# A change to a kernel

A Trainium2 kernel in raw Bass. Each change is traced through the code before it is run; then its result is given, and at the end why.

## The inputs

From the reference program:

~~~python
kernel_name = 'mk_adaln_d2_jaxref_r8_89d2e4'
~~~

The reference program's inputs, by name, type and shape:

~~~text
L0_attn_inputs: float32 [1, 2048, 128]
L0_attn_WQ: float32 [128, 128]
L0_attn_WK: float32 [128, 128]
L0_attn_WV: float32 [128, 128]
L0_ffn_Wr: float32 [128, 16]
L0_ffn_br: float32 [16]
L0_ffn_W1: float32 [16, 128, 512]
L0_ffn_b1: float32 [16, 512]
L0_ffn_W2: float32 [16, 512, 128]
L0_ffn_b2: float32 [16, 128]
L0_c: float32 [1, 128]
L0_wmod: float32 [128, 768]
L1_attn_W_qkvb: float32 [3088, 128]
L1_attn_W_o: float32 [128, 1024]
L1_attn_ln_g: float32 [128]
L1_attn_ln_b: float32 [128]
L1_ffn_gate_w: float32 [128, 16]
L1_ffn_gate_b: float32 [16]
L1_ffn_w1: float32 [16, 128, 176]
L1_ffn_b1: float32 [16, 176]
L1_ffn_w3: float32 [16, 128, 176]
L1_ffn_b3: float32 [16, 176]
L1_ffn_w2: float32 [16, 176, 128]
L1_ffn_b2: float32 [16, 128]
L1_ffn_sw1: float32 [128, 352]
L1_ffn_sb1: float32 [352]
L1_ffn_sw3: float32 [128, 352]
L1_ffn_sb3: float32 [352]
L1_ffn_sw2: float32 [352, 128]
L1_ffn_sb2: float32 [128]
L1_c: float32 [1, 128]
L1_wmod: float32 [128, 768]
~~~

## The kernel

This version passes the check below. Parts that the changes do not touch are left out, as marked.

~~~python
import functools
from contextlib import ExitStack
import concourse.bass as bass
from concourse import mybir
ALU = mybir.AluOpType
ACT = mybir.ActivationFunctionType
AX_X = mybir.AxisListType.X
F32 = mybir.dt.float32
BF16 = mybir.dt.bfloat16
I32 = mybir.dt.int32
U32 = mybir.dt.uint32
P = 128
# ... lines 13 to 17 left out
def settle(eng, passed):
    eng.sem_inc(passed, 1)
# ... lines 20 to 34 left out
def run_unrolled(n, ring, work, steps=None):
# ... lines 36 to 54 left out
def run_slots(eng, n, ring, work, look_up=None):
# ... lines 56 to 66 left out
def build(nc, x, WQ, WK, WV, Wr0, br0, W1, b1, W2, b2, c01, wmod0, wmod1,
          WqkvbT, WoT, ln_g, ln_b, Wr1, br1, w1, b1e, w3, b3e, w2, b2e,
          sw1, sb1, sw3, sb3, sw2, sb2, out):
    T, D = x.shape
    NT = T // P
# ... lines 72 to 83 left out
    PADT = T + 2 * BAND
    TOPK = 2
    NX = 16
    SLOTS = TOPK * T // P + E - 1
    REGION = T + P
# ... lines 89 to 92 left out
    assert D == P and T % (2 * P) == 0 and SLOTS <= P
    xs = [nc.dram_tensor(f"sorted_tokens_{l}", [ROWS, RW], F32, kind="Internal").ap() for l in range(2)]
    ys = [nc.dram_tensor(f"results_{l}", [TOPK * T, D], F32, kind="Internal").ap() for l in range(2)]
    with ExitStack() as ctx:
# ... lines 97 to 119 left out
        rows0 = late[:, 0:NT * TOPK * RW].rearrange("p (t k w) -> p t k w", t=NT, k=TOPK)
# ... lines 121 to 128 left out
        before = sb("before", [P, P], BF16)
        ones = sb("ones", [P, P], BF16)
        zeros = sb("zeros", [P, RW])
        result_row = sb("result_row", [P, NT, TOPK], I32)
# ... lines 133 to 136 left out
        real_tiles = sb("real_tiles", [1, 1], I32)
# ... lines 138 to 141 left out
        gates = sb("gates", [P, NT, TOPK])
# ... lines 143 to 148 left out
        rows_all = sb("rows", [P, NR * TOPK * RW])
        rows = rows_all[:, :].rearrange("p (b k w) -> p b k w", b=NR, k=TOPK)
# ... lines 151 to 188 left out
        xg = [work[:, RW * b:RW * b + RW] for b in range(NX)]
        yo = [work[:, 4736 + D * b:4736 + D * b + D] for b in range(NX)]
# ... lines 191 to 201 left out
        passed = sem("passed")
# ... lines 203 to 222 left out
        def ln_stats(dve, n, src, t, b):
            settle(dve, passed)
            dve.bn_stats(n["stats"][:, b % 2, :], src).then_inc(n["moments"], 1)
        def ln_moments(dve, n, t, b):
            dve.wait_ge(n["moments"], 2 * t + 1)
            settle(dve, passed)
# ... lines 229 to 252 left out
        def router(layer, ln, scale_shift, logits_ps, rank_ps, xT_ps):
            n = f"router{layer}_"
            kept = NT // 2 if layer else 2
            return {
# ... lines 257 to 269 left out
                "at": sb(n + "at", [P, NT // 2, 4], I32),
# ... lines 271 to 307 left out
        def pick_parts(dve, r):
            def add_bias(t, h, g, k):
                dve.wait_ge(r["logits"], t + 1)
                c = g if r["layer"] else h
                dve.tensor_tensor(r["lg"][:, c, :, :], r["logits_ps"],
                                  brB[:, r["layer"], :].unsqueeze(1).to_broadcast([P, 2, E]),
                                  ALU.add).then_inc(r["picked"], 1)
            def largest(t, h, g, k):
                dve.wait_ge(r["picked"], k + 1)
                settle(dve, passed)
# ... lines 318 to 320 left out
            def indices(t, h, g, k):
# ... lines 322 to 324 left out
                settle(dve, passed)
# ... lines 326 to 334 left out
            def one_hot(t, h, g, k):
                dve.wait_ge(r["picked"], k + 5)
                dve.tensor_tensor(r["hot"][:, h, :, :, :],
                                  expert_id[:, :].unsqueeze(1).unsqueeze(1).to_broadcast([P, 2, TOPK, E]),
                                  r["ti"][:, h, :, 0:TOPK].unsqueeze(3).to_broadcast([P, 2, TOPK, E]),
                                  ALU.is_equal).then_inc(r["picked"], 1)
            def both(t, h, g, k):
                dve.wait_ge(r["picked"], k + PICK[r["layer"]] - 1)
                after(dve, r["rank"], g - 1)
                dve.tensor_tensor(r["pick"][:, h, :, :], r["hot"][:, h, :, 0, :], r["hot"][:, h, :, 1, :],
                                  ALU.add).then_inc(r["picked"], 1)
# ... lines 346 to 373 left out
        def place_parts(dve, r):
            def by_expert(t, h, g, k):
                dve.wait_ge(r["rank"], g + 1)
                dve.tensor_tensor(r["rk"][:, h, :, :], r["rank_ps"],
                                  region_at[:, :].unsqueeze(1).to_broadcast([P, 2, E]),
                                  ALU.add).then_inc(r["placed"], 1)
                dve.tensor_tensor(macc[:, r["layer"], :, :], macc[:, r["layer"], :, :], r["pick"][:, h, :, :],
                                  ALU.add).then_inc(r["placed"], 1)
# ... lines 382 to 392 left out
            def summed(t, h, g, k):
                dve.wait_ge(r["placed"], k + 3)
                dve.reduce_max(r["at"][:, g, :],
# ... lines 396 to 408 left out
        def pool_double(pool, r, t, b):
            pool.wait_ge(r["ln"]["normed"], t + 1)
            settle(pool, passed)
            a = t % NR
            pool.tensor_copy(rows[:, a, 1, 0:D], rows[:, a, 0, 0:D]).then_inc(r["doubled"], 1)
            pool.tensor_copy(rows[:, a, :, D:D + 1].rearrange("p k a -> p (k a)").bitcast(I32),
                             result_row[:, bass.ds(t, 1), :].rearrange("p a k -> p (a k)")).then_inc(r["doubled"], 1)
# ... lines 416 to 421 left out
        router0 = router(0, ln2, (mcol[:, 0, 2:3], mcol[:, 0, 3:4]), *small,
# ... lines 423 to 430 left out
        routers = [router0, router1]
# ... lines 432 to 444 left out
        t_real = sem("t_real_slots")
        d_free = sem("d_work_free")
        z_sent = sem("zero_rows_sent")
        e_x = [sem(f"e_x{b}") for b in range(NX)]
        e_y = [sem(f"e_y{b}") for b in range(NX)]
        e_yb = sem("e_biased_result")
        e_xT, e_xTc, e_h, e_hb, e_hT, e_hTc, e_o, e_yo = (
            sem("e_xT"), sem("e_xTc"), sem("e_hidden"), sem("e_hb"), sem("e_hT"), sem("e_hTc"),
            sem("e_out"), sem("e_yo"))
# ... lines 454 to 468 left out
        def zero_rows(eng, engine, l, first, count):
            eng.wait_ge(t_counted, l + 1)
            for a in range(first, first + count, 8):
                n = table(engine, counts, 0, T)(a, 8)
                for i in range(8):
                    eng.dma_start(xs[l][bass.ds(n[i] + (a + i) * REGION, P), :], zeros[:, :]).then_inc(z_sent, 16)
        def table(engine, entries, at, top):
            def look_up(t, count):
                _, values = nc.values_load_multi_w_load_instructions(
                    entries[0:1, bass.ds(t + at, count)], engines=[engine], min_val=0, max_val=top,
                    skip_runtime_bounds_check_because="experts are made with a minimum against E - 1, rows and "
                                                      "counts come from the counts of at most T tokens")
                return values
            return look_up
        def uses(b):
            return len(range(b, SLOTS, NX))
        def hidden_half(b, c):
            return bank[:, 1 + 2 * (2 * c // C0) + b % 2, (c % (C0 // 2)) * P:(c % (C0 // 2) + 1) * P]
        def landed(l, t):
            return 32 * (t // NX) if l == 0 else 32 * uses(t % NX) + 16 * (t // NX)
        def moved(l, t):
            return 16 * (l * uses(t % NX) + t // NX)
        def all_row(ap, n):
            return ap.rearrange("(a n) -> a n", a=1).to_broadcast([P, n])
        def xt(t):
            return xres[:, bass.ds(t * D, D)]
        block = ctx.enter_context(nc.Block())
        @block.sync
        def _(sp):
# ... lines 498 to 526 left out
            for l in range(2):
                zero_rows(sp, mybir.EngineType.SP, l, 0, (E // 2, E)[l])
                sp.wait_ge(t_ready, l + 1)
                def rows_written():
                    sp.wait_ge(z_sent, 32 + 16 * E * (l + 1))
                    if l == 0:
                        for h in range(2):
                            sp.wait_ge(router0["sent"][h], SENT0)
# ... lines 535 to 537 left out
                def load(t, b, q, row):
                    if l or t >= NX:
                        after(sp, e_xT, l * SLOTS + t - NX + 1)
                        settle(sp, passed)
                        after(sp, e_y[b], moved(l, t))
                        settle(sp, passed)
                    sp.dma_start(xg[b], xs[l][bass.ds(row, P), :]).then_inc(e_x[b], 16)
                def load_expert(t):
# ... lines 546 to 548 left out
                    sp.dma_start(w1r[t % NW].rearrange("p (a h) -> p a h", a=1),
                                 W1[bass.ds(e, 1), :, :].rearrange("e d h -> d e h")).then_inc(e_x[t % NX], 16)
                place = table(mybir.EngineType.SP, tbl, 0, ROWS - P)
                if l == 0:
# ... lines 553 to 556 left out
                    for s in range(SLOTS + NW):
                        if s < SLOTS:
                            load(s, s % NX, s // NX, place(s, 1)[0])
# ... lines 560 to 564 left out
                else:
                    rows_written()
                    run_slots(sp, SLOTS, NX, [(0, None), (0, load)], place)
                def wait_real_results():
                    sp.wait_ge(t_real, l + 1)
                    n = sp.value_load(real_tiles[0:1, 0:1], min_val=NT * TOPK, max_val=SLOTS)
                    for b in range(NX):
                        sp.wait_ge(e_y[b], (n + (NX - 1 - b)) // NX * 16 + 16 * l * uses(b))
                        settle(sp, passed)
                def weights1(t, b, q):
                    e = bass.ds(t, 1)
# ... lines 576 to 585 left out
                def results(t, b, q):
                    if b % 2:
                        return
                    if not (isinstance(t, int) and t < 4):
                        sp.wait_ge(d_x, 2 * (t - 2))
                        settle(sp, passed)
                    to = yg_first[:, 2 * D * b:2 * D * (b + 2)] if t < 4 else big[:, ob + 2 * D * b:ob + 2 * D * (b + 2)]
                    sp.dma_start(to.rearrange("p (a e) -> p a e", a=2), pair_rows(0, t)).then_inc(d_g[b // 2], 16)
                def pair_rows(l, t):
                    return (ys[l].rearrange("(n k) d -> n (k d)", k=TOPK)[bass.ds(t * P, 2 * P), :]
                            .rearrange("(a p) e -> p a e", a=2))
                wait_real_results()
                if l == 0:
                    results(0, 0, 0)
                    results(2, 2, 0)
                    for b in range(NX):
                        sp.wait_ge(e_y[b], 16 * uses(b))
                    settle(sp, d_free)
                    sp.wait_ge(e_o, SLOTS)
                    sp.wait_ge(e_yo, SLOTS)
# ... lines 606 to 614 left out
                    for h in range(NT // 2):
                        sp.wait_ge(g_x, 2 * h + 2)
                        sp.dma_start(out[2 * h * P:2 * (h + 1) * P, :].rearrange("(a p) d -> p a d", a=2),
                                     xres[:, 2 * h * D:2 * (h + 1) * D].rearrange("p (a d) -> p a d", a=2)
                                     ).then_inc(g_st, 16)
            sp.wait_ge(g_st, 16 * (NT // 2))
            for b in range(NX):
                sp.wait_ge(e_y[b], 32 * uses(b))
        @block.gpsimd
        def _(pool):
            pool.memset(zeros[:, :], 0.0)
            pool.memset(eps[:, :], EPS)
            pool.memset(ones[:, :], 1.0)
            pool.memset(macc[:, :, :, :], 0.0)
            pool.memset(hT[:, 0:BAND], 0.0)
            pool.memset(hT[:, BAND + T:PADT], 0.0)
            pool.memset(kT[:, 0:BAND], 0.0)
            pool.memset(kT[:, BAND + T:PADT], 0.0)
            pool.memset(rows_all[:, :], 0.0)
            pool.memset(sm[:, :, WIN:WIN + 2], 0.0)
            pool.memset(pr[:, :, WIN + 1:2 * P], 0.0)
            pool.memset(work[:, 6020:6144], 0.0)
            pool.iota(result_row[:, :, :], [[TOPK * P, NT], [1, TOPK]], base=0, channel_multiplier=TOPK)
            pool.memset(ident[:, :], 0.0)
            pool.memset(band[:, :], 1.0)
            pool.memset(before[:, :], 1.0)
            pool.memset(upto[:, :], 1.0)
            pool.iota(expert_id[:, :], [[1, E]], base=0, channel_multiplier=0, allow_small_or_imprecise_dtypes=True)
            pool.iota(region_at[:, :], [[REGION, E]], base=0, channel_multiplier=0, allow_small_or_imprecise_dtypes=True)
            pool.iota(slot_id[:, :], [[0, 1]], base=0, channel_multiplier=1,
                      allow_small_or_imprecise_dtypes=True).then_inc(s_consts, 1)
            pool.wait_ge(s_consts, 1)
            pool.affine_select(out=ident[:, :], in_=ident[:, :], compare_op=ALU.not_equal, fill=1.0, base=0,
                               pattern=[[1, P]], channel_multiplier=-1)
            pool.affine_select(out=band[:, :], in_=band[:, :], compare_op=ALU.is_ge, fill=0.0, base=0,
                               pattern=[[1, WIN]], channel_multiplier=-1)
            pool.memset(zeros[:, D:D + 1].bitcast(I32), NOWHERE)
            pool.affine_select(out=before[:, :], in_=before[:, :], compare_op=ALU.is_ge, fill=0.0, base=-1,
                               pattern=[[1, P]], channel_multiplier=-1)
            pool.affine_select(out=upto[:, :], in_=upto[:, :], compare_op=ALU.is_ge, fill=0.0, base=0,
                               pattern=[[1, E]], channel_multiplier=-1).then_inc(s_consts, 1)
            pool.wait_ge(s_consts, 2)
            pool.affine_select(out=band[:, :], in_=band[:, :], compare_op=ALU.is_ge, fill=0.0, base=2 * BAND - 1,
                               pattern=[[-1, WIN]], channel_multiplier=1).then_inc(s_consts, 1)
            def ends_ready(half):
                pool.memset(ends_of[half][0:2 * BAND, :, D:D + 1], 1.0).then_inc(a_tail, 1)
            def tails(g):
                pool.wait_ge(a_v, g + 2)
                pool.tensor_copy(ends_of[g // 2][0:2 * BAND, 4 * (g % 2):4 * (g % 2) + 4, 0:D],
                                 V[0:2 * BAND, 4 * g + 1:4 * g + 5, 0:D]).then_inc(a_tail, 1)
            pool.memset(V[:, :, D:D + 1], 1.0).then_inc(a_tail, 1)
            pool.tensor_copy(rows0[:, :, :, D:D + 1].rearrange("p t k a -> p (t k a)").bitcast(I32),
                             result_row[:, :, :].rearrange("p t k -> p (t k)")).then_inc(a_tail, 1)
            ends_ready(0)
            tails(0)
            def send0(t, b, q):
                if b % 2 == 0:
                    return
                g = t // 2
                pool.wait_ge(ln2["normed"], t + 1)
                pool.wait_ge(router0["placed"], RANK * (g + 1))
                pool.wait_ge(router0["gated"], GATE * (g + 1))
                for i in range(2):
                    for k in range(TOPK):
                        c = 2 * i + k
                        pool.indirect_dma_start(xs[0], bass.IndirectOffsetOnAxis(router0["at"][:, g, c:c + 1], 0),
                                                rows0[:, t - 1 + i, k, :], None).then_inc(router0["sent"][b // 2], 16)
            tails(1)
            tails(2)
            ends_ready(1)
            send0(1, 1, 0)
            send0(3, 3, 0)
            tails(3)
            for t in range(5, NT, 2):
                send0(t, t % 4, t // 4)
            def scatter_results(l):
                def stage(t, b, q, e):
                    pool.wait_ge(e_yo, l * SLOTS + t + 1)
                    pool.indirect_dma_start(ys[l], bass.IndirectOffsetOnAxis(xg[b][:, D:D + 1].bitcast(I32), 0),
                                            yo[b], None,
# ... lines 695 to 700 stand in the diff
                    after(pool, d_x, 2 * t + k)
                    y = yg_first[:, 2 * D * b:2 * D * (b + 1)] if t < 4 else yg[b]
                    pool.tensor_tensor(xt(t), xt(t), y[:, k * D:(k + 1) * D], ALU.add).then_inc(d_x, 1)
            def product(t, b, q):
                pool.wait_ge(d_f, 2 * t + 2)
                f = ef[b % 2]
                pool.tensor_tensor(rf[b % 2][:, 0:HD], f[:, 0:HD], f[:, HD:2 * HD], ALU.mult).then_inc(d_qk, 1)
            def residual(t, b, q):
                pool.wait_ge(ln4["normed"], t + 1)
                pool.tensor_tensor(ya[b], ln4["xn"][b], lnG[:, 0, :], ALU.mult).then_inc(d_y, 1)
                pool.wait_ge(d_y, 3 * t + 1)
                pool.tensor_tensor(ya[b], ya[b], lnG[:, 1, :], ALU.add).then_inc(d_y, 1)
                pool.wait_ge(d_y, 3 * t + 2)
                pool.tensor_tensor(xt(t), xt(t), ya[b], ALU.add).then_inc(d_y, 1)
            def double1(t, b, q):
                pool_double(pool, router1, t, b)
            def send1(i):
                def stage(t, b, q):
                    if b % 2 == 0:
                        return
                    g = t // 2
                    pool.wait_ge(router1["placed"], RANK * (g + 1))
                    pool.wait_ge(router1["doubled"], 2 * (t + i) if i else 2 * t)
                    for k in range(TOPK):
                        c = 2 * i + k
                        pool.indirect_dma_start(xs[1], bass.IndirectOffsetOnAxis(router1["at"][:, g, c:c + 1], 0),
                                                rows[:, (t - 1 + i) % NR, k, :], None).then_inc(sent1(g), 16)
                return stage
            run_unrolled(NT, 4, [
                (5, residual), (0, add_results), (10, send1(0)), (6, double1), (3, product), (8, send1(1))])
            run_slots(pool, SLOTS, NX, [(0, scatter_results(1))])
        @block.scalar
        def _(act):
            act.dma_start(wmod[:, 0, :], wmod0).then_inc(ld_c, 16)
            act.preload_act_table_set("natural_log_exp_and_others")
            for k, w in ((1, WK), (2, WV)):
                act.dma_start(Wa[:, k, :], w).then_inc(ld_attn, 16)
            act.wait_ge(ld_silu, 16)
            act.activation(sc[:, 0, :], cT[:, :], ACT.Exp, scale=-1.0).then_inc(s_silu_act, 1)
            act.dma_start(wmod[:, 1, :], wmod1).then_inc(ld_c1, 16)
            act.dma_start(Wa[:, 0, :], WQ).then_inc(ld_attn, 16)
            act.wait_ge(s_consts, 3)
            def deviations(g):
                act.wait_ge(a_mv, 4 * (g + 1))
                act.activation(r1[:, 0, 4 * g:4 * g + 4], mv1[:, 4 * g:4 * g + 4, 1], ACT.Ln,
                               bias=eps[:, :]).then_inc(a_rstd, 1)
                act.wait_ge(a_rstd, 2 * g + 1)
                act.activation(r1[:, 1, 4 * g:4 * g + 4], r1[:, 0, 4 * g:4 * g + 4], ACT.Exp,
                               scale=-0.5).then_inc(a_rstd, 1)
            def hidden(g):
                act.wait_ge(a_xT, g + 1)
                act.activation(hT[:, 512 * g + BAND:512 * (g + 1) + BAND], bank[:, g % 2, :], ACT.Identity,
                               bias=mcol[:, 0, 0:1], scale=mcol[:, 0, 1:2]).then_inc(a_h, 1)
            def keys(g):
                act.wait_ge(a_kp, g + 1)
                act.copy(kT[:, 512 * g + BAND:512 * (g + 1) + BAND], bank[:, 2, :]).then_inc(a_k, 1)
            deviations(0)
            deviations(1)
            act.wait_ge(s_mod_ready, 2)
            hidden(0)
            deviations(2)
            hidden(1)
            deviations(3)
            keys(0)
            hidden(2)
            hidden(3)
            def beside(s):
                if s in (4, 5, 10):
                    keys({4: 1, 5: 2, 10: 3}[s])
            def queries(t, b, q):
                act.wait_ge(b_q, t + 1)
                after(act, b_s, t - 1)
                act.copy(qT[:, b % 2, :], bank[:, 0, 0:P]).then_inc(b_qT, 1)
            def exps(t, b, q):
                act.wait_ge(b_nm, t + 1)
                after(act, b_pT, t - 1)
                act.activation(pr[:, b % 2, 0:WIN + 1], sm[:, b % 2, 0:WIN + 1], ACT.Exp,
                               bias=st6[:, 2, b:b + 1]).then_inc(b_p, 1)
            def probs(t, b, q):
                act.wait_ge(b_pT, t + 1)
                after(act, b_o, t - 1)
                act.copy(pT[:, b % 2, :], bank[:, 3, 0:2 * P]).then_inc(b_pTc, 1)
            def modulate0(t, b, q):
                act_modulate(act, router0, t, b)
            def deviation2(t, b, q):
                ln_deviation(act, ln2, t, b)
            def exps0(t, b, q):
                act_exps(act, router0, t, b, q)
            run_led(NT, 4, [
                (3, probs), (2, exps), (0, queries), (5, modulate0), (4, deviation2), (6, exps0)], beside)
            def tokens(l, scale_shift):
                def stage(t, b, q, e):
                    act.wait_ge(e_xT, l * SLOTS + t + 1)
                    after(act, e_h, l * SLOTS + t - 1)
# ... lines 795 to 797 left out
            def relu(t, b, q, e):
                act.wait_ge(e_h, t + 1)
                after(act, e_o, t - 1)
                for c in range(C0 // 2):
                    last = act.activation(hbT[b % 2][:, c * P:(c + 1) * P], hidden_half(b, c), ACT.Relu,
                                          bias=b1c[:, bass.ds(e * C0 + c, 1)])
# ... lines 804 to 806 left out
            run_slots(act, SLOTS, NX, [(0, tokens(0, router0["ss"])), (0, None), (1, relu)],
# ... lines 808 to 895 left out
            for t in range(T // 512):
                shared_silu(t)
            def silu(t, b, q, e):
                act.wait_ge(e_hb, SLOTS + t + 1)
                after(act, e_hT, t - 1)
                act.activation(act1[b % 2], hb[b % 2][:, 0:H1], ACT.Silu).then_inc(e_silu, 1)
            def act_turned(t, b, q, e):
                act.wait_ge(e_hT, t + 1)
                act.wait_ge(e_o, SLOTS + t - 1)
                act.copy(hbT[b % 2][0:K1, 0:2 * P], bank[0:K1, 3 + b % 2, 0:2 * P]).then_inc(e_hTc, 1)
            run_slots(act, SLOTS, NX, [(2, silu), (0, tokens(1, router1["ss"])), (3, act_turned)])
# ... lines 907 to 910 left out
        def _(dve):
# ... lines 912 to 917 left out
            link(dve.tensor_scalar(sc[:, 1, :], sc[:, 0, :], 1.0, None, ALU.add))
# ... lines 919 to 921 left out
            def stats(g):
                dve.wait_ge(ld_x[g], 16)
                settle(dve, passed)
                for t in range(4 * g, 4 * g + 4):
                    dve.bn_stats(stats1[:, t, :], xt(t)).then_inc(a_st, 1)
            def moments(g):
                dve.wait_ge(a_st, 4 * (g + 1))
                settle(dve, passed)
                for t in range(4 * g, 4 * g + 4):
                    dve.bn_aggr(mv1[:, t, :], stats1[:, t, :]).then_inc(a_mv, 1)
            def columns(l):
# ... lines 933 to 935 left out
                dve.tensor_scalar(mcols[:, :, 1], cols[:, :, 1], 1.0, None, ALU.add).then_inc(s_mod_ready, 1)
            def gate_vectors(bk, first, last):
# ... lines 938 to 943 left out
                link(dve.scalar_tensor_tensor(gB[:, :, :, :].rearrange("p l k n -> p (l k) n")[:, c, :], gtmp[:, 2, c, :],
                                              -1.0, gtmp[:, 0, c, :], ALU.add, ALU.mult))
# ... lines 946 to 954 left out
            def scaled(g):
                dve.wait_ge(a_rstd, 2 * g + 2)
                after(dve, a_xT, g - 1)
                for t in range(4 * g, 4 * g + 4):
                    dve.tensor_scalar(xn1[:, t % 8, :], xt(t), mv1[:, t, 0:1], r1[:, 1, t:t + 1],
# ... lines 960 to 984 left out
            def window_sums():
# ... lines 986 to 988 left out
                dve.tensor_tensor(hwin[:, 0, :], even[:, :, 0], even[:, :, 1], ALU.add).then_inc(a_hs, 1)
                dve.wait_ge(a_hs, NT // 4 + 2)
                dve.scalar_tensor_tensor(hwin[:, 1, :], hwin[:, 0, :], htot[:, :],
                                         hblk[:, 1:2 * NT + 1].rearrange("p (t k) -> p t k", k=2)[:, :, 1],
                                         ALU.subtract, ALU.add).then_inc(a_hs, 1)
            dve.wait_ge(s_consts, 3)
            def outside_rows(g):
                half = g // 2
                dve.wait_ge(a_w, g + 1)
                if g % 2 == 0:
                    dve.wait_ge(a_tail, 3)
                    dve.memset(ends_of[half][2 * BAND:2 * BAND + 1, :, D:D + 1], float(T - WIN)).then_inc(a_wr, 1)
# ... lines 1001 to 1020 left out
            def masked(t, b, q):
                dve.wait_ge(b_s, t + 1)
                after(dve, b_p, t - 1)
                settle(dve, passed)
# ... lines 1025 to 1032 left out
            def add_attended(t, b, q):
                dve.wait_ge(b_inv, t + 1)
                dve.scalar_tensor_tensor(xt(t), bank[:, 4, 0:D], st6[:, 1, b:b + 1], xt(t),
                                         ALU.mult, ALU.add).then_inc(b_x, 1)
            def measure2(t, b, q):
                dve.wait_ge(b_x, t + 1)
                ln_stats(dve, ln2, xt(t), t, b)
            def moments2(t, b, q):
                ln_moments(dve, ln2, t, b)
            def norm2(t, b, q):
                dve.wait_ge(ln2["rstd"], 2 * t + 2)
                dve.tensor_scalar(rows0[:, t, :, 0:D], xt(t).unsqueeze(1).to_broadcast([P, TOPK, D]),
                                  ln2["mv"][:, b, 0:1], ln2["r"][:, b, 1:2],
                                  ALU.subtract, ALU.mult).then_inc(ln2["normed"], 1)
            picks, places = pick_parts(dve, router0), place_parts(dve, router0)
# ... lines 1048 to 1055 left out
            def tiles_of_experts(l):
# ... lines 1057 to 1059 left out
                step(1, dve.tensor_scalar(tiles_int[:, 0, :], by_row, float(P - 1), None, ALU.add))
                step(2, dve.tensor_scalar(tiles_int[:, 1, :], tiles_int[:, 0, :], 7, None, ALU.logical_shift_right))
                step(3, dve.tensor_copy(tiles_per[:, :], tiles_int[:, 1, :]))
            def places_of_slots(l):
# ... lines 1064 to 1071 left out
                step(10, dve.scalar_tensor_tensor(slot_vals[:, 0:1], sl[:, 0:1], float(REGION), sl[:, 2:3],
                                                  ALU.mult, ALU.add))
# ... lines 1074 to 1078 left out
            def count_real_slots(l):
                dve.tensor_copy(real_tiles[:, :], cumt[0:1, 0, E - 1:E]).then_inc(t_real, 1)
# ... lines 1081 to 1084 left out
            def relu_half(t, b, q, e):
                dve.wait_ge(e_h, t + 1)
                after(dve, e_o, t - 1)
                for c in range(C0 // 2, C0):
                    last = dve.tensor_scalar(hbT[b % 2][:, c * P:(c + 1) * P], hidden_half(b, c),
                                             b1c[:, bass.ds(e * C0 + c, 1)], 0.0, ALU.add, ALU.max)
                last.then_inc(e_hb, 1)
            def biased(t, b, q, e):
                dve.wait_ge(e_h, SLOTS + t + 1)
                after(dve, e_act, t - 1)
                dve.tensor_tensor(hb[b % 2][:, 0:2 * H1], bank[:, 1 + b % 2, 0:2 * H1],
                                  bias_big[:, bass.ds(e * 2 * H1, 2 * H1)], ALU.add).then_inc(e_hb, 1)
            def result(t, b, q, e):
                dve.wait_ge(e_o, t + 1)
                after(dve, e_yo, t - 1)
                dve.tensor_tensor(yb[b % 2], bank[:, 5 + b % 2, 0:D], b2B[:, bass.ds(e * D, D)],
                                  ALU.add).then_inc(e_yb, 1)
            def gated_result(t, b, q, e):
                dve.wait_ge(e_yb, t + 1)
                after(dve, e_y[b], moved(0, t))
                dve.scalar_tensor_tensor(yo[b], yb[b % 2], xg[b][:, D + 1:D + 2], gB[:, 0, 1, :],
                                         ALU.mult, ALU.mult).then_inc(e_yo, 1)
# ... lines 1107 to 1111 left out
            run_slots(dve, SLOTS, NX, [(3, result), (0, None), (3, gated_result), (1, relu_half)], experts)
            def layer1_constants(t, b, q):
# ... lines 1114 to 1118 left out
                link(dve.tensor_scalar(cent[:, :], ident[:, :], -1.0 / D, None, ALU.add))
                link(dve.reduce_sum(wo_sums[:, :], Wo[:, :, :], AX_X))
                link(dve.scalar_tensor_tensor(Wo[:, :, :], wo_sums[:, :].unsqueeze(2).to_broadcast([P, HD // P, D]), -1.0 / D,
                                              Wo[:, :, :], ALU.mult, ALU.add))
# ... lines 1123 to 1125 left out
            def measure3(t, b, q):
                dve.wait_ge(d_x, 2 * t + 2)
                ln_stats(dve, ln3, xt(t), t, b)
            def feature(k):
                def stage(t, b, q):
                    dve.wait_ge(d_e, 4 * t + 2 * k + 2)
                    dve.scalar_tensor_tensor(ef[b % 2][:, k * HD:(k + 1) * HD],
                                             bank[:, 2 * k:2 * k + 2, :].rearrange("p a n -> p (a n)"), 0.0,
                                             ef[b % 2][:, k * HD:(k + 1) * HD], ALU.max, ALU.add).then_inc(d_f, 1)
# ... lines 1135 to 1141 left out
            def sigmoid_product(t, b, q):
                dve.wait_ge(d_eb, 3 * t + 3)
                dve.wait_ge(d_sum, DS * t + 2)
                dve.scalar_tensor_tensor(sums[:, 2, :], eb[:, b % 2, 3, :], 1.0, sums[:, 1, :], ALU.add, ALU.mult
# ... lines 1146 to 1170 left out
            def measure5(t, b, q):
                dve.wait_ge(d_y, 3 * t + 3)
                ln_stats(dve, ln5, xt(t), t, b)
            def norm5(t, b, q):
                wait_rows_sent(dve, t)
                ln_scale(dve, ln5, xt(t), t, b)
            def moments3(t, b, q):
                ln_moments(dve, ln3, t, b)
            def scale3(t, b, q):
                after(dve, d_xT, t - 1)
                ln_scale(dve, ln3, xt(t), t, b)
# ... lines 1182 to 1190 left out
            def shared_kept(c):
                m = SC[c][1]
                dve.wait_ge(f_h, 2 * c + 2)
                dve.tensor_scalar(sh_gated[0][c][0:m, :], bank[0:m, 2 * c + 1, :], sb13[0:m, 1, c:c + 1], None,
                                  ALU.add).then_inc(f_g, 1)
            def shared_gate(t, c):
# ... lines 1197 to 1202 left out
                else:
                    after(dve, f_o, t - 1)
                    dve.wait_ge(f_h, 2 * (len(SC) * t + c) + 2)
                    dve.scalar_tensor_tensor(sh_gated[t % 2][c][0:m, :], bank[0:m, 2 * c + 1, :], sb13[0:m, 1, c:c + 1],
                                             sh_silu[c][0:m, :], ALU.add, ALU.mult).then_inc(f_g, 1)
            def shared_add(t):
                dve.wait_ge(f_o, t + 1)
                xi = xres[:, t * 512:(t + 1) * 512]
                dve.tensor_tensor(xi, xi, bank[:, 6, :], ALU.add).then_inc(f_x, 1)
# ... lines 1212 to 1214 left out
            top_dx = router1["dx"][:, NT * E:NT * (E + TOPK)].rearrange("p (t k) -> p t k", k=TOPK)
            def gate_differences():
                dve.tensor_tensor(dx1, lg1, top1[:, :, 0:1].to_broadcast([P, NT, E]), ALU.subtract
                                  ).then_inc(router1["gated"], 1)
                dve.tensor_tensor(top_dx, top1[:, :, 0:TOPK], top1[:, :, 0:1].to_broadcast([P, NT, TOPK]), ALU.subtract
# ... lines 1220 to 1259 left out
            def result1(t, b, q, e):
                dve.wait_ge(e_o, SLOTS + t + 1)
                after(dve, e_yo, SLOTS + t - 1)
                dve.tensor_tensor(yb[b % 2], bank[:, 5 + b % 2, 0:D], b2B[:, bass.ds(e * D, D)],
                                  ALU.add).then_inc(e_yb, 1)
            def scaled_result1(t, b, q, e):
                dve.wait_ge(e_yb, SLOTS + t + 1)
                after(dve, e_y[b], moved(1, t))
                dve.tensor_tensor(yo[b], yb[b % 2], gB[:, 1, 1, :], ALU.mult).then_inc(e_yo, 1)
# ... lines 1269 to 1271 left out
            run_slots(dve, SLOTS, NX, [(5, result1), (1, biased), (5, scaled_result1), (2, gated), (0, None)], experts)
            ex1 = router1["ex"][:, 0:NT * E].rearrange("p (t e) -> p t e", e=E)
            top_ex = router1["ex"][:, NT * E:NT * (E + TOPK)].rearrange("p (t k) -> p t k", k=TOPK)
# ... lines 1275 to 1279 left out
            dve.tensor_tensor(gates[:, :, :], top_ex, router1["se"][:, 1, :].unsqueeze(2).to_broadcast([P, NT, TOPK]),
                              ALU.mult).then_inc(router1["gated"], 1)
            dve.wait_ge(router1["gated"], 5)
            def add_result(t, k):
                y = y_all[:, (2 * t + k) * D:(2 * t + k + 1) * D]
                dve.scalar_tensor_tensor(xt(t), y, gates[:, t, k:k + 1], xt(t),
                                         ALU.mult, ALU.add).then_inc((g_first, g_x)[k], 1)
# ... lines 1287 to 1294 left out
        def _(pe):
# ... lines 1296 to 1338 left out
            def beside(s):
# ... lines 1340 to 1366 left out
                elif s == 12:
                    pe.wait_ge(a_k, 4)
                    pe.matmul(bank[0:2 * BAND, 2, 0:D], hT[:, T:T + 2 * BAND], Wa[:, 2, :],
# ... lines 1370 to 1381 left out
            def query(t, b, q):
# ... lines 1383 to 1385 left out
                pe.matmul(bank[:, 0, 0:P], Wa[:, 0, :], hT[:, bass.ds(t * P + BAND, P)],
                          start=True, stop=True).then_inc(b_q, 1)
            def score(t, b, q):
# ... lines 1389 to 1391 left out
                pe.matmul(bank[:, 1, 0:WIN], qT[:, b % 2, :], kT[:, bass.ds(t * P, WIN)],
# ... lines 1393 to 1411 left out
            def router_turn0(t, b, q):
                pe_transpose(pe, router0, t, b)
            def router_logits0(t, b, q):
                if b % 2 == 0 and t >= 2:
                    pe.wait_ge(router0["picked"], PICK[0] * (t // 2 - 1) + 1)
                pe_logits(pe, router0, t, b)
            def rank0(t, b, q):
                if t == 1:
                    pe.wait_ge(a_v, 4)
                pe_rank(pe, router0, t, b, q)
# ... lines 1422 to 1445 left out
            def slot_turn(l):
                def stage(t, b, q, e):
                    pe.wait_ge(e_x[b], landed(l, t) + (32 if l == 0 else 16))
                    after(pe, e_xTc, l * SLOTS + t - 1)
# ... lines 1450 to 1459 left out
            def slot_hidden1(t, b, q, e):
                pe.wait_ge(e_xTc, SLOTS + t + 1)
                after(pe, e_hb, SLOTS + t - 1)
                pe.matmul(bank[:, 1 + b % 2, 0:2 * H1], xgT[b % 2], w13s[:, bass.ds(e * 2 * H1, 2 * H1)],
                          start=True, stop=True).then_inc(e_h, 1)
            def slot_out(t, b, q, e):
# ... lines 1466 to 1468 left out
                for c in range(C0):
                    last = pe.matmul(bank[:, 5 + b % 2, 0:D], hbT[b % 2][:, c * P:(c + 1) * P],
                                     W2s[:, bass.ds(e * H0 + c * D, D)], start=(c == 0), stop=(c == C0 - 1))
# ... lines 1472 to 1475 left out
            run_slots(pe, SLOTS, NX, [(0, slot_turn(0)), (1, slot_hidden), (2, slot_out), (0, None)], experts)
            pe.wait_ge(e_yo, SLOTS)
# ... lines 1478 to 1595 left out
            pe.wait_ge(f_x, T // 512)
            pe.wait_ge(t_ready, 2)
            def slot_turn_act(t, b, q, e):
                pe.wait_ge(e_act, t + 1)
                after(pe, e_hTc, SLOTS + t - 1)
# ... lines 1601 to 1604 left out
            def slot_out1(t, b, q, e):
                pe.wait_ge(e_hTc, SLOTS + t + 1)
                after(pe, e_yb, SLOTS + t - 1)
                for c in range(2):
                    last = pe.matmul(bank[:, 5 + b % 2, 0:D], hbT[b % 2][0:K1, c * P:(c + 1) * P],
                                     w2s[:, bass.ds(e * 2 * D + c * D, D)], start=(c == 0), stop=(c == 1))
                last.then_inc(e_o, 1)
            pe.wait_ge(ld_w1, 96 * E)
            run_slots(pe, SLOTS, NX, [(1, slot_hidden1), (0, None), (0, slot_turn(1)), (3, slot_turn_act),
                                      (4, slot_out1)], experts)
def kernel(**inputs):
# ... lines 1616 to 1619 left out
    T, D = a["L0_attn_inputs"].shape[1:]
# ... lines 1621 to 1624 left out
    arrays = {
        "x": a["L0_attn_inputs"].reshape(T, D), "WQ": a["L0_attn_WQ"], "WK": a["L0_attn_WK"], "WV": a["L0_attn_WV"],
# ... lines 1627 to 1630 left out
        "WqkvbT": np.concatenate(blocks, axis=0).T, "WoT": a["L1_attn_W_o"].T,
# ... lines 1632 to 1643 left out
    args["out"] = nc.dram_tensor("out_x", (T, D), F32, kind="ExternalOutput").ap()
    build(nc, **args)
    r = run_bass_kernel_spmd(nc, [feed], core_ids=[0])
    return r.results[0]["out_x"].reshape(1, T, D)
~~~

## The check

Each version is built for the chip and then run in the instruction-level simulator with its race detector on. The run must end, and the outputs must be finite and agree with the reference within bounds. A version can fail by a data race, a semaphore race, a deadlock, NaN or inf, wrong values, a read of memory that it has not written, or a refusal by the build. The simulator fills memory that was never written with NaN and refuses most reads of bytes that still belong to an earlier tile.

## Change 1, to the kernel above

~~~diff
--- before.py
+++ after.py
@@ -695,6 +695,8 @@
                                             bounds_check=TOPK * T - 1, oob_is_err=False).then_inc(e_y[b], 16)
                 return stage
             run_slots(pool, SLOTS, NX, [(0, scatter_results(0))])
+            pool.wait_ge(e_yo, SLOTS)
+            pool.indirect_dma_start(xt(0), None, ys[0], bass.IndirectOffsetOnAxis(router0['at'][:, 0, 0:1], 0), bounds_check=TOPK * T - 1, oob_is_err=False, compute_op=ALU.add).then_inc(e_y[0], 16)
             def add_results(t, b, q):
                 pool.wait_ge(d_g[b // 2], 16 * (q + 1))
                 for k in range(TOPK):
~~~

### Trace

1. The diff has one hunk, on the gpsimd queue, after `run_slots(pool, SLOTS, NX, [(0, scatter_results(0))])` and before `add_results`.
   - Line one waits `e_yo >= SLOTS`.
   - Line two is an indirect gather with add. Source is DRAM `ys[0]`, indices are `router0['at'][:, 0, 0:1]`, destination is `xt(0)` = `xres[:, 0:D]`, and it adds 16 to `e_y[0]`.

2. Operands. `at` is I32 `[P, NT // 2, 4]`, so the index is one int per partition. `ys[0]` is F32 `[TOPK * T, D]`, and `xt(0)` is added to F32 rows, so no cast is seen. Accumulate and indirect DMA belong to the gpsimd path in the Trainium skill's DMA page. `at` holds positions in `xs` (expert times `REGION` plus rank), some above `TOPK*T-1`. `oob_is_err=False` is the form the scatter already uses. Nothing printed makes the build refuse it.

3. What does the added wait prove? `stage` of the last scatter already did `pool.wait_ge(e_yo, l * SLOTS + t + 1)` with l=0, t=SLOTS-1, which is the same value. So the wait is redundant. It proves that DVE finished every `yo[b]`, not that every scatter has landed.

4. Which scatters are known complete at the gather? `gated_result(t)` does `after(dve, e_y[b], moved(0, t))`, with `moved(0,t)=16*(t//NX)`. The 512-column groups 0 to 3 suggest T=2048, and E=8 is assumed for this trip count; then SLOTS=32+7=39.
   - First trip t=0: the value is 0, so nothing is proved.
   - Middle trip t=20, b=4: 16, so scatter 4 has landed.
   - Last trip t=38, b=6: 32, so scatter 22 has landed.
   
   Scatters 23 to 38 are only issued. With any E the last 16 scatters are unproved.

5. Does queue order close that? The DMA page of the Trainium skill says a DMA that reads what an earlier DMA wrote needs the earlier completion semaphore; the same queue is no substitute. The Pool queue holds no `wait_ge(e_y[...])` between the last scatter and the gather. The gather reads rows of `ys[0]`, and the unproved scatters write result rows of the same tensor. In-range indices are ranks in expert 0's region (0, 1, ...) and expert 1's region (from 2176). Those are result rows of early and middle tokens, whose experts may sit in late slots. So a write to and a read of `ys[0]` are unordered.

6. The destination: who touches `xt(0)` next? `add_results(0)` waits `pool.wait_ge(d_g[b // 2], 16 * (q + 1))`, then runs `pool.tensor_tensor(xt(t), xt(t), ...)` for t=0. `d_g[0]` comes from SP `results(0, 0, 0)`, issued after `wait_real_results`. That waits `e_y[0] >= (n+15)//16*16`; for n=33..39 the value is 48, which the three scatters of b=0 (t=0, 16, 32) supply alone. No wait requires the gather's 16. The accumulate's read and write of `xt(0)` therefore have no order against the Pool add, and the DMA page warns that a write landing inside an accumulate is lost. This second hazard does not depend on the index values beyond some being in range.

7. Earlier users of `xt(0)`: `norm2(0)` and `measure2(0)` precede the layer-0 slots through `normed`, `placed` and the sends, so those close.

8. Semaphore `e_y[0]`. Previously one scatter per b was in flight, because of the chain in step 4. Now scatter 32 and the gather may both be in flight on `e_y[0]`. SP's `sp.wait_ge(e_y[b], 16 * uses(b))` = 48 can be filled by a mix of scatter 32 and gather increments. In layer 1, `after(sp, e_y[b], moved(l, t))` at t=16 waits 64, which the gather alone supplies before layer 1's slot-0 scatter, so `xg[0]` may be reloaded too early. That is a genuine semaphore race, though later in time.

9. Deadlock: extra increments only raise values, and all waits are `wait_ge`, so none hangs.

10. Values: rows chosen by `xs` positions are added to tokens 0..127, an unrelated term, so the output would be wrong even with ordering. That shows only at the end.

11. Ranking. The unordered `ys[0]` read arises when the gather runs, ahead of the Pool add on `xt(0)` and ahead of the final comparison. The semaphore mix on `e_y[0]` is the nearest rival, since its increment comes with the gather's completion. The forecast is a data race reported first, with a semaphore race as the second possibility.

Verdict before the run: it fails with a data race (chance of passing: 3 in 100).

### Result

The version failed with a data race.

~~~text
RaceCondition: Single-core race (core 0)
READ(results_0) without proper synchronization with prior op WRITE(results_0) that updates e_y5 to 48, but this READ only waited on e_y5 >= 32. Both are SDMA packets (numbered per (queue, engine) ring, over the whole run, in the order their producers registered them): prior is packet #69 on SWDGE queue 0 (qPoolDynamic) engine 0; current is packet #79 on SWDGE queue 0 (qPoolDynamic) engine 1: different SDMA engines of one queue, and nothing but a waited semaphore orders packets across engines. Remedy: wait the earlier DMA's semaphore before issuing the later one, or keep every packet of one des [cut]
Prior Instruction I-2605 :  PL DMACopy out=[dt.float32@results_0_set:[[128, 4096], [1, 128]]] in=[dt.float32@work_set+5376:[[7168, 128], [1, 128]], dt.int32@work_set+778:[[7168, 128], [1, 1]], R[Pool_val_4095_2603]] queue=qPoolDynamic mode=Copy oob_is_err=False cce_op=AluOpType.bypass single_packet=False ant_dge_precooked=False  update:S[e_y5]+=16
Current Instruction I-2645 :  PL DMACopy out=[dt.float32@xres_set:[[2048, 128], [1, 128]]] in=[dt.float32@results_0_set:[[128, 4096], [1, 128]], dt.int32@router0_at_set:[[32, 128], [1, 1]], R[Pool_val_4095_2643]] queue=qPoolDynamic mode=Copy oob_is_err=False cce_op=AluOpType.add single_packet=False ant_dge_precooked=False  update:S[e_y0]+=16
~~~

## Trying a fix

Steps 4 and 5 found it: I-2645 reads `results_0` knowing only `e_y5` >= 32, while scatter I-2605 raises it to 48. The message is cut in its remedy. Steps 6, 8 and 10 name three further faults of the gather, mended too: no completion wait, shared `e_y[0]`, wrong indices.

~~~diff
--- before.py
+++ after.py
@@ -488,5 +488,5 @@
             return 32 * (t // NX) if l == 0 else 32 * uses(t % NX) + 16 * (t // NX)
         def moved(l, t):
-            return 16 * (l * uses(t % NX) + t // NX)
+            return 16 * (l * (uses(t % NX) + (1 if t % NX == 0 else 0)) + t // NX)
         def all_row(ap, n):
             return ap.rearrange("(a n) -> a n", a=1).to_broadcast([P, n])
@@ -570,5 +570,5 @@
                     n = sp.value_load(real_tiles[0:1, 0:1], min_val=NT * TOPK, max_val=SLOTS)
                     for b in range(NX):
-                        sp.wait_ge(e_y[b], (n + (NX - 1 - b)) // NX * 16 + 16 * l * uses(b))
+                        sp.wait_ge(e_y[b], (n + (NX - 1 - b)) // NX * 16 + 16 * l * (uses(b) + (1 if b == 0 else 0)))
                         settle(sp, passed)
                 def weights1(t, b, q):
@@ -620,5 +620,5 @@
             sp.wait_ge(g_st, 16 * (NT // 2))
             for b in range(NX):
-                sp.wait_ge(e_y[b], 32 * uses(b))
+                sp.wait_ge(e_y[b], 32 * uses(b) + (16 if b == 0 else 0))
         @block.gpsimd
         def _(pool):
@@ -697,8 +697,12 @@
             run_slots(pool, SLOTS, NX, [(0, scatter_results(0))])
             pool.wait_ge(e_yo, SLOTS)
-            pool.indirect_dma_start(xt(0), None, ys[0], bass.IndirectOffsetOnAxis(router0['at'][:, 0, 0:1], 0), bounds_check=TOPK * T - 1, oob_is_err=False, compute_op=ALU.add).then_inc(e_y[0], 16)
+            for b in range(NX):
+                pool.wait_ge(e_y[b], 16 * uses(b))
+            pool.indirect_dma_start(xt(0), None, ys[0], bass.IndirectOffsetOnAxis(result_row[:, 0, 0:1], 0), bounds_check=TOPK * T - 1, oob_is_err=False, compute_op=ALU.add).then_inc(e_y[0], 16)
+            pool.wait_ge(e_y[0], 16 * uses(0) + 16)
+            settle(pool, d_x)
             def add_results(t, b, q):
                 pool.wait_ge(d_g[b // 2], 16 * (q + 1))
-                for k in range(TOPK):
+                for k in range(1 if t == 0 else 0, TOPK):
                     after(pool, d_x, 2 * t + k)
                     y = yg_first[:, 2 * D * b:2 * D * (b + 1)] if t < 4 else yg[b]
~~~

Sixteen waits count every layer-0 scatter before the read, so the gather's increment of `e_y[0]` follows all counted ones. Its completion is awaited before the Pool add, and layer-1 totals for b=0 rise by 16. `result_row[:, 0, 0:1]` makes the gather replace the k=0 add of tile 0; `settle(pool, d_x)` supplies that count. No semaphore is added. Risks are left-out waits on `e_y[0]` and the sequencer increment of `d_x`. Chance of passing: 80 in 100.

The patched version passed the check.

The pass confirms that the read of `ys[0]`, the accumulate into `xt(0)` and the raised `e_y[0]` totals agree with the check; no hunk was tested alone, and the patched version was not run on a chip. The patch cures the fault and keeps the gather, which now does the k=0 add of tile 0. It gives up the change's index, and Pool's adds now also wait for the gather and for the scatters of the slots past the real ones, which `wait_real_results()` leaves out.

## Why change 1 failed

The deciding rule, from the message and from the DMA page of the Trainium skill, is that across DMA engines a shared queue does not show that an earlier DMA's write has landed; a wait for its full completion semaphore does. Before the change, SP read `ys[0]` only after `wait_real_results()`, and Pool added to `xt(0)` only after `d_g`. A chip could read stale rows: n is at least `NT * TOPK`=32, so slot 31 is always real and its scatter unproved. Which rows collide depends on the data (not run).

The trace in hindsight. Steps 4 and 5 decided it. The assumed size in step 4 was wrong, though its conclusion about the last 16 scatters stands for any E.

The message confirms T=2048 (bound 4095, `xres` row 2048). Its numbers also speak against E=8: the scatter is packet #69 and instruction I-2605, the gather is packet #79 and I-2645. At one packet and four instructions per indirect DMA, nine scatters, slots 38 to 46, lie between, which gives SLOTS=47 and E=16. So the last trip of step 4 is t=46, which proves scatter 30, and the unproved scatters are 31 to 46, not 23 to 38; the range of n in step 6 ends at 47, with the same value 48. Steps 3 and 4 also lean on the bodies of `run_slots` and `after`, which are left out.

The failing run stopped at the `results_0` pair. The unordered accumulate into `xt(0)` (step 6), the mixed counts on `e_y[0]` (step 8) and the wrong values (step 10) were never reported by a run. The patched version mends all three together, so its pass does not show which of them the check would have reported next.

To carry over. When a change adds a DMA that reads a DRAM tensor other DMAs scatter into, find the completion-semaphore value that has been waited for on each scatter, by the issuing engine or by an engine whose later signal it waits for; a compute semaphore that released those scatters, or a shared queue, does not show that they landed.
